# A change to a kernel

A Trainium2 kernel in raw Bass. Each change is traced through the code before it is run; then its result is given, and at the end why.

## The inputs

From the reference program:

~~~python
kernel_name = 'mk_decoder_preln_d1_seqx_r8_7b2801'
~~~

The reference program's inputs, by name, type and shape:

~~~text
x: float32 [128, 64, 128]
ctx_1024: float32 [128, 64, 128]
L0_attn_Wq: float32 [128, 128]
L0_attn_Wk: float32 [8, 128]
L0_attn_Wv: float32 [8, 128]
L0_xattn_Wi0: float32 [512, 256]
L0_xattn_Wh0: float32 [512, 128]
L0_xattn_bi0: float32 [512]
L0_xattn_bh0: float32 [512]
L0_xattn_Wi1: float32 [512, 128]
L0_xattn_Wh1: float32 [512, 128]
L0_xattn_bi1: float32 [512]
L0_xattn_bh1: float32 [512]
L0_xattn_Wq: float32 [128, 128]
L0_xattn_Wo: float32 [128, 256]
L0_xattn_bo: float32 [128]
L0_ffn_router_W: float32 [128, 8]
L0_ffn_router_b: float32 [8]
L0_ffn_W1: float32 [8, 128, 512]
L0_ffn_b1: float32 [8, 512]
L0_ffn_W2: float32 [8, 512, 128]
L0_ffn_b2: float32 [8, 128]
~~~

## The kernel

This version passes the check below. Parts that the changes do not touch are left out, as marked.

~~~python
from contextlib import ExitStack
import concourse.bass as bass
from concourse import mybir
F32 = mybir.dt.float32
F16 = mybir.dt.float16
BF16 = mybir.dt.bfloat16
I32 = mybir.dt.int32
U32 = mybir.dt.uint32
ALU = mybir.AluOpType
ACT = mybir.ActivationFunctionType
AX = mybir.AxisListType
P = 128
B, T, D = 128, 64, 128
NPAIR = B // 2
NH, DK = 16, 8
HG = 4
EPS = 1e-5
GB = B // 2
GP = GB // 2
NE, FF = 8, 512
FC = FF // P
WIDE = 512 // GP
SCORE = 3 * WIDE
PAD = (SCORE - 4) // 2
# ... lines 25 to 31 stand in the diff
NROWS = NE * REGION + NE * P
RING = 8
SLOTS = 4
HEAD = 8
TAIL = 4
WX0, WA0, WH0, WI1, WH1 = 0, 4, 8, 12, 16
def wait(eng, semaphore, value):
# ... lines 39 to 45 stand in the diff
        block_sems = []
        def sem(name):
            block_sems.append(nc.alloc_semaphore(name=name))
            return block_sems[-1]
        def clear_semaphores():
            nc.clear_and_free_semaphores(block_sems)
            nc.all_engine_barrier()
            block_sems.clear()
        def sbp(name, shape, dt=F32):
            return persist.enter_context(nc.sbuf_tensor(name, shape, dt))
        ident = sbp("ident", [P, P])
        ones = sbp("ones", [P, P])
        pm = sbp("pm", [P, 2])
        X = sbp("X", [P, NPAIR * D])
# ... lines 60 to 68 stand in the diff
        recurrence_ctx = ExitStack()
        def sbr(name, shape, dt=F32):
            return recurrence_ctx.enter_context(nc.sbuf_tensor(name, shape, dt))
        KH = sbr("KH", [P, 2, B * T], F16)
        VH = sbr("VH", [P, 2, NPAIR, D], F16)
        XT = sbr("XT", [P, 2, B, T], F16)
        WL = sbr("WL", [P, 20, 2, P], F16)
        WO2 = sbr("WO2", [P, 2, P], F16)
        BL = sbr("BL", [P, 2, 4 * P], BF16)
        onesb = sbr("onesb", [P, GB], BF16)
        II = sbr("II", [P, 64])
# ... lines 80 to 88 left out
        with ExitStack() as c1:
            def sb(name, shape, dt=F32):
                return c1.enter_context(nc.sbuf_tensor(name, shape, dt))
            def ps(name, shape, dt=F32):
                return c1.enter_context(nc.psum_tensor(name, shape, dt))
# ... lines 94 to 108 left out
            psA = ps("psA", [P, 2, 512])
            psV = ps("psV", [P, 2, 512])
            psS = ps("psS", [P, 512])
# ... lines 112 to 131 left out
            with nc.Block() as block:
                @block.sync
                def _(sync):
                    sync.dma_start(CT, ctxT).then_inc(s_ctx, 16)
                    sync.dma_start(xwq_sb[:, :], xwq).then_inc(s_wo, 16)
                    sync.dma_start(wo_sb[:, :, :], woT.rearrange("(a p) n -> p a n", a=2)).then_inc(s_wo, 16)
# ... lines 138 to 140 left out
                    sync.dma_start(bo_sb[:, :], bo.rearrange("(p a) -> p a", a=1)).then_inc(s_wo, 16)
# ... lines 142 to 144 left out
                def _(act):
# ... lines 146 to 155 left out
                    for blk in range(20):
                        col = (S0 if blk < 12 else S1) + (8 if blk % 4 == 2 else 0)
                        nc.scalar.activation(WL[:, blk, 0, :], wl32[:, blk * P:(blk + 1) * P], ACT.Copy,
                                             scale=sc[:, col:col + 1]).then_inc(a_w, 1)
                    nc.scalar.activation(WO2[:, 0, :], wo_sb[:, 1, :], ACT.Copy,
                                         scale=sc[:, SV:SV + 1]).then_inc(a_w, 1)
                    for c in range(16):
# ... lines 163 to 166 left out
                        nc.scalar.activation(VH[:, 0, 4 * c:4 * c + 4, :],
                                             psV[:, c % 2, :].rearrange("p (n d) -> p n d", d=D), ACT.Copy,
                                             scale=sc[:, SV:SV + 1]).then_inc(a_v, 1)
                @block.gpsimd
                def _(pool):
                    pool.memset(bb[:, :, :], 0.0).then_inc(s_bz, 1)
                    pool.memset(ident[:, :], 0.0).then_inc(s_const, 1)
# ... lines 174 to 188 left out
                def _(pe):
                    pe.wait_ge(s_const, 9)
                    pe.wait_ge(v_mx, 8)
                    nc.tensor.transpose(psS[0:8, 0:P], mx[:, :], ident[:, :]).then_inc(p_sc, 1)
# ... lines 193 to 195 left out
                    for c in range(16):
# ... lines 197 to 202 left out
                        for n in range(4):
                            mm = nc.tensor.matmul(psV[:, c % 2, n * P:(n + 1) * P],
                                                  CT[:, (4 * c + n) * P:(4 * c + n + 1) * P], wo_sb[:, 0, :],
                                                  start=True, stop=True)
                        mm.then_inc(p_v, 1)
                @block.vector
                def _(dve):
# ... lines 210 to 228 left out
                    nc.vector.tensor_scalar(dg[:, :], ident[0:8, 0:8], mxr[:, 0:1], None, ALU.mult).then_inc(v_sc, 1)
                    dve.wait_ge(p_sc, 2)
                    n = 2
                    def step(ins):
                        nonlocal n
                        n += 1
                        ins.then_inc(v_sc, 1)
                        dve.wait_ge(v_sc, n)
# ... lines 237 to 249 left out
                    nc.vector.tensor_reduce(pm[:, :], ident[:, :].rearrange("p (h k) -> p h k", h=2), AX.X,
                                            ALU.add).then_inc(v_pm, 1)
# ... lines 252 to 256 left out
                    nc.vector.tensor_reduce(par[:, 0:1], ident[0:64, 0:64:2], AX.X, ALU.add).then_inc(v_b, 1)
                    nc.vector.tensor_reduce(par[:, 1:2], ident[0:64, 1:64:2], AX.X, ALU.add).then_inc(v_b, 1)
# ... lines 259 to 264 left out
                    def step2(ins):
                        nonlocal n2
                        n2 += 1
                        ins.then_inc(v_b, 1)
# ... lines 269 to 281 left out
                    for blk in range(20):
                        col = (S0 if blk < 12 else S1) + (8 if blk % 4 == 2 else 0)
# ... lines 284 to 301 left out
        with ExitStack() as c2:
            def sb(name, shape, dt=F32):
                return c2.enter_context(nc.sbuf_tensor(name, shape, dt))
            def ps(name, shape, dt=F32):
                return c2.enter_context(nc.psum_tensor(name, shape, dt))
# ... lines 307 to 376 left out
            with nc.Block() as block:
                @block.tensor
                def _(pe):
                    pe.wait_ge(v_c, 5)
                    pe.wait_ge(v_w2, QA + 2)
                    def split3(out, w, x, first=0):
                        for k, (a, b) in enumerate(((0, 0), (1, 0), (0, 1))):
                            mm = nc.tensor.matmul(out, w(a), x(b), start=(k == 0), stop=(k == 2))
                        return mm
                    def scores(n, u):
                        for a in range(QA):
                            for b in range(2):
                                for g in range(4):
                                    mm = nc.tensor.matmul(
# ... lines 391 to 395 left out
                    def step(i, u):
# ... lines 397 to 407 left out
                        if has(i - 1):
# ... lines 409 to 413 left out
                            for k in range(4):
                                c0 = 256 + k % 2 * P
                                mm = nc.tensor.transpose(psSc[:, k // 2, c0:c0 + P], pv[:, k * P:(k + 1) * P], ident[:, :])
                            mm.then_inc(p_ot, 1)
                        if has(i):
                            pe.wait_ge(a_ex, i + 1)
                            for hp in range(8):
                                mm = nc.tensor.transpose(psT[:, hp // 4, (hp % 4) * P:(hp % 4 + 1) * P],
# ... lines 422 to 432 left out
                        if has(i + 1):
                            wait(pe, v_vb, i + 1)
                            for b in range(2):
                                for h in range(2):
                                    mm = split3(psK[64 * h:64 * h + 64, 2 * P + DK * b:2 * P + DK * (b + 1)],
# ... lines 438 to 441 left out
                        if has(i):
                            pe.wait_ge(v_vb, i + 1)
                            for half in range(2):
                                pe.wait_ge(a_pt, 2 * i + half + 1)
                                for w, c0 in ((VB[:, u, :, :, :], 0), (ob[:, :, :, :], 256)):
                                    for j in range(4):
                                        mm = nc.tensor.matmul(psT[32 * j:32 * j + 32, 0, c0 + half * P:c0 + (half + 1) * P],
# ... lines 449 to 462 left out
                    def step(i, u):
                        if has(i - 1):
                            n = i - 1
                            act.wait_ge(p_o, n + 1)
                            wait(act, p_ot, n)
                            nc.scalar.activation(pv[:, :], psT[:, 0, :], ACT.Copy).then_inc(a_o, 1)
                        if has(i + 2):
                            n = i + 2
                            act.wait_ge(p_xt, n + 1)
                            nc.scalar.activation(xh[:, u, 0, :], psK[:, 0:P], ACT.Copy, scale=S).then_inc(a_xh, 1)
                        if has(i):
                            wait(act, p_o, i)
                            for k in range(2):
                                act.wait_ge(p_pt, 2 * i + k + 1)
                                nc.scalar.activation(prT[:, 4 * k:4 * k + 4, :].rearrange("p n t -> p (n t)"),
                                                     psT[:, k, :], ACT.Copy).then_inc(a_pt, 1)
                        if has(i + 2):
                            n = i + 2
                            act.wait_ge(p_q, n + 1)
                            wait(act, v_qs, n)
                            nc.scalar.activation(hq[:, :], psQ[:, :], ACT.Copy, scale=lo[:, 0:1]).then_inc(a_hq, 1)
                            act.wait_ge(p_v, i + 3)
                            nc.scalar.activation(hk[:, :], psK[:, P:2 * P], ACT.Copy, scale=lo[:, 1:2]).then_inc(a_hq, 1)
                        if has(i + 1):
                            act.wait_ge(v_sub, i + 2)
                            pn = pr[:, 1 - u, :, :].rearrange("p h k -> p (h k)")
                            nc.scalar.activation(pn, pn, ACT.Exp, scale=s2[:, 3:4]).then_inc(a_ex, 1)
                    run_steps(act, step)
                @block.vector
                def _(dve):
# ... lines 493 to 535 left out
                    def step(i, u):
# ... lines 537 to 600 left out
                        if has(i - 1):
# ... lines 602 to 604 left out
                            nc.vector.tensor_tensor(xrow, xrow, yv[:, :, :].rearrange("p (g a) d -> p a g d", g=4),
                                                    ALU.add).then_inc(v_x1, 1)
# ... lines 607 to 610 left out
        with ExitStack() as c3:
            def sb(name, shape, dt=F32):
                return c3.enter_context(nc.sbuf_tensor(name, shape, dt))
# ... lines 614 to 617 left out
            psX = c3.enter_context(nc.psum_tensor("psX", [P, 2, 512], F32))
# ... lines 619 to 628 left out
            with nc.Block() as block:
# ... lines 630 to 634 left out
                def _(pe):
                    for c in range(NC4):
                        if c >= 2:
                            pe.wait_ge(v_xt, c - 1)
                        for n in range(4):
                            pe.wait_ge(v_xn, 4 * c + n + 1)
                            mm = nc.tensor.transpose(psX[:, c % 2, n * P:(n + 1) * P], xn[:, (4 * c + n) % 8, :], ident[:, :])
                        mm.then_inc(p_xt, 1)
# ... lines 643 to 653 left out
                def _(dve):
# ... lines 655 to 657 left out
                    nc.vector.tensor_scalar(sd[:, :], mv[:, :, 1], EPS, None, ALU.add).then_inc(v_st3z, 1)
# ... lines 659 to 675 left out
        with ExitStack() as c4:
            def sb(name, shape, dt=F32):
                return c4.enter_context(nc.sbuf_tensor(name, shape, dt))
# ... lines 679 to 684 left out
            for g in range(2):
# ... lines 686 to 706 left out
                ps = lambda n: c4.enter_context(nc.psum_tensor(f"{n}_{t}", [P, 512], F32))
# ... lines 708 to 739 left out
            psF = c4.enter_context(nc.psum_tensor("psF", [P, 512], F32))
            x1r = sb("x1r", [P, SLOTS, D])
            TOK = sb("TOK", [P, SLOTS, ROW])
            XN = sb("XN", [P, D])
# ... lines 744 to 752 left out
            rowno = sb("rowno", [P, T], I32)
# ... lines 754 to 777 left out
            cnti = sb("cnti", [P, NE], I32)
            unit = sb("unit", [P, NE])
            end = sb("end", [P, NE])
            tilestart = sb("tilestart", [P, NT])
            past = sb("past", [P, NT, NE])
            tex = sb("tex", [P, NT])
            rowf = sb("rowf", [P, NT])
            lasti = sb("lasti", [P, NE], I32)
# ... lines 786 to 788 left out
            d_w = sem("d_w")
# ... lines 790 to 817 left out
            def live(n):
                return not isinstance(n, int) or 0 <= n < T
            def run_steps(eng, first_half, step, turn):
# ... lines 821 to 823 left out
                with nc.Fori(HEAD, T - TAIL - turn + 1, turn, engines=[eng.engine], hint_back_edge=True) as t:
                    for k in range(turn):
                        step(t + k, (HEAD + k) % SLOTS)
                for t in range(T - TAIL, T + 4):
                    step(t, t % SLOTS)
            def run_halves(half, eng, turn):
                def step(t, m):
                    if not isinstance(t, int) or t < T - 1:
                        half(G[1], G[0], t, t, t, m)
                        half(G[0], G[1], t + 1, t, t, m)
                    elif t == T - 1:
                        half(G[1], G[0], t, t, t, m)
                        half(None, G[1], None, t, t, m)
                    else:
                        half(None, None, None, None, t, m, 0)
                        half(None, None, None, None, t, m, 1)
                run_steps(eng, lambda: half(G[0], None, 0, None, None, None, None), step, turn)
            with nc.Block() as block:
                @block.sync
                def _(sync):
                    sync.dma_start(rw_sb[:, :], rw).then_inc(d_rw, 16)
                    sync.dma_start(rb_sb[:, :], rb.rearrange("(a n) -> a n", a=1).broadcast_to([P, NE])).then_inc(d_rw, 16)
                    def load(n, u):
                        wait(sync, v_x2, n - SLOTS + 1)
                        sync.dma_start(x1r[:, u, :], x1_dram[:, bass.ds(n, 1), :].rearrange("b t d -> b (t d)")).then_inc(d_x1[u], 16)
                    for n in range(SLOTS):
                        load(n, n)
# ... lines 851 to 857 stand in the diff
                    with sync.Fori(SLOTS, T - SLOTS + 1, SLOTS) as n:
                        for u in range(SLOTS):
                            load(n + u, u)
                    sync.wait_ge(v_last, 1)
                    for e in range(NE // 2):
                        row = sync.value_load(lasti[0:1, e:e + 1], min_val=0, max_val=NROWS - P)
                        sync.dma_start(xs_dram[bass.ds(row, P), :], zt[:, :]).then_inc(d_z, 16)
                    sync.wait_ge(d_w, 48)
                    sync.wait_ge(d_z, 16 * 2 * NE)
                    for u in range(SLOTS):
                        sync.wait_ge(d_sc[u], 16 * (T // SLOTS))
                @block.tensor
                def _(pe):
                    pe.wait_ge(s_zero, 18)
                    def gates(q, layer, blk, mov, parts=((0, 0), (1, 0), (0, 1))):
                        for j in range(4):
                            for w, m in parts:
                                mm = nc.tensor.matmul(q.z[layer][:, j * GB:(j + 1) * GB], WL[:, blk + j, w, :],
                                                      mov[m], start=False, stop=False, skip_group_check=True)
                        return mm
# ... lines 878 to 882 left out
                    def bias(q, layer):
# ... lines 884 to 886 left out
                    def early0h(q):
                        bias(q, 0)
# ... lines 889 to 892 left out
                    def early1(q):
                        bias(q, 1)
                        gates(q, 1, WH1, [q.h[1][:, 0:GB, k] for k in range(2)])
                    def turn_a(n):
# ... lines 897 to 899 left out
                        nc.tensor.transpose(psE[:, 0:P], A32[:, :], ident[:, :]).then_inc(p_e1, 1)
                    def turn_xn(n):
                        pe.wait_ge(v_xn, n + 1)
                        pe.wait_ge(v_x2, n + 2) if live(n + 1) else None
                        nc.tensor.transpose(psE[:, 0:P], XN[:, :], ident[:, :]).then_inc(p_e2, 1)
                    def ranks(t):
                        wait(pe, a_lr, t - 3)
                        if live(t - 4):
# ... lines 908 to 910 left out
                            mm = nc.tensor.matmul(psF[:, NE:2 * NE], ones16[:, :], acc[:, :], start=False, stop=True)
                        if live(t - 3):
                            mm = nc.tensor.matmul(psF[:, 0:NE], onesb128[:, :], rbw[:, :], start=True, stop=False)
                        elif live(t - 4):
                            mm.then_inc(p_lr, 1)
# ... lines 916 to 921 left out
                    def half(L, A, lt, at, t, m, odd=-1):
                        odd = A.g if A else odd
                        last = isinstance(at, int) and at == T - 1
                        def scores(n0, n1):
                            for n in range(n0, n1):
                                pair = A.g * GP + n
                                for k in range(2):
                                    mm = nc.tensor.matmul(A.S[:, WIDE * n:WIDE * n + streamed(n)],
# ... lines 930 to 932 left out
                            return mm
# ... lines 934 to 938 left out
                        if A:
# ... lines 940 to 943 left out
                            for k in range(2):
                                mm = nc.tensor.matmul(A.S[0:64, 0:64], A.sm[:, :, k], II[:, :],
                                                      start=(k == 0), stop=(k == 1))
                            mm.then_inc(A.s_st, 1)
# ... lines 948 to 956 left out
                        if A:
                            pe.wait_ge(A.s_pe, at + 1)
                            nc.tensor.transpose(A.S[:, 128:256], A.pe[:, :], ident[:, :]).then_inc(A.s_pt, 1)
# ... lines 960 to 971 left out
                        if A:
                            pe.wait_ge(A.s_pm, 2 * at + 2)
                            for n in range(GP):
                                pair = A.g * GP + n
                                for k in range(2):
                                    mm = nc.tensor.matmul(A.M[:, WIDE * n:WIDE * (n + 1)], VH[:, k, pair, :],
                                                          A.pm[:, 2 * n:2 * n + WIDE // 2, :].rearrange("p b k -> p (b k)"),
                                                          start=False, stop=False, skip_group_check=True)
                            mm.then_inc(A.s_mx, 1)
# ... lines 981 to 988 left out
                    pe.wait_ge(g_acc, T)
                    pe.wait_ge(a_lr, T + 1)
                    nc.tensor.matmul(psF[:, 0:NE], ones16[:, :], acc[:, :], start=True, stop=True).then_inc(p_lr, 1)
                @block.scalar
                def _(act):
                    def half(L, A, lt, at, t, m, odd=-1):
# ... lines 995 to 999 left out
                        def out_gate(l):
                            act.wait_ge(L.s_tg[l], lt + 1)
                            nc.scalar.activation(L.os[l][:, :], L.gt[l][:, 3, :], ACT.Copy, scale=S / 2,
                                                 bias=S / 2).then_inc(L.s_os[l], 1)
# ... lines 1004 to 1043 left out
                    for e in range(NE // 2, NE):
                        row = act.value_load(lasti[0:1, e:e + 1], min_val=0, max_val=NROWS - P)
                        act.dma_start(xs_dram[bass.ds(row, P), :], zt[:, :]).then_inc(d_z, 16)
                @block.gpsimd
                def _(pool):
# ... lines 1049 to 1053 left out
                    pool.iota(rowno[:, :], pattern=[[1, T]], base=0, channel_multiplier=T).then_inc(g_c, 1)
                    for e in range(NE):
                        pool.memset(wgt[:, e:e + 1], float(NE - e)).then_inc(g_c, 1)
                        pool.memset(acc[:, e:e + 1], float(e * (REGION // P))).then_inc(g_c, 1)
# ... lines 1058 to 1061 left out
                    pool.memset(zt[:, AT_ROW:].bitcast(I32), NOWHERE).then_inc(g_c, 1)
# ... lines 1063 to 1080 left out
                    def rstd(n):
# ... lines 1082 to 1084 left out
                        pool.tensor_scalar(ve[:, :], mv[:, 1:2], EPS, None, ALU.add).then_inc(g_r, 1)
# ... lines 1086 to 1091 left out
                        pool.tensor_scalar(yu[:, :], yu[:, :], vh[:, 0:1], 1.5, ALU.mult, ALU.add).then_inc(g_r, 1)
                        after(k + 5)
                        pool.tensor_tensor(rs[:, :], yr[:, :], yu[:, :], ALU.mult).then_inc(g_rs, 1)
                    def place(n, u):
# ... lines 1096 to 1099 left out
                        pool.tensor_tensor(w4[:, :], w8[:, 0:4], w8[:, 4:8], ALU.add).then_inc(g_pl, 1)
                        ready(g_pl, k + 2)
                        pool.tensor_tensor(w2s[:, :], w4[:, 0:2], w4[:, 2:4], ALU.add).then_inc(g_pl, 1)
                        ready(g_pl, k + 3)
                        pool.tensor_scalar(slot[:, u:u + 1], w2s[:, 0:1], w2s[:, 1:2], -1.0, ALU.add, ALU.mult).then_inc(g_pl, 1)
                        pool.tensor_tensor(acc[:, :], acc[:, :], one[:, :], ALU.add).then_inc(g_acc, 1)
# ... lines 1106 to 1111 left out
                    def copy_xn(n, u):
                        ready(v_xn, n + 1)
                        pool.tensor_copy(TOK[:, u, 0:D], XN[:, :]).then_inc(g_xn, 1)
                        pool.tensor_copy(TOK[:, u, AT_ROW:].bitcast(I32), rowno[:, bass.ds(n, 1)]).then_inc(g_xn, 1)
# ... lines 1116 to 1134 left out
                def _(dve):
                    dve.wait_ge(s_zero, 18)
                    for e in range(NE):
                        dve.memset(first[:, e:e + 1], float(e * REGION)).then_inc(v_c, 1)
                    dve.memset(tilestart[:, :], float(P)).then_inc(v_c, 1)
# ... lines 1140 to 1142 left out
                    def bias_step(ins):
                        nonlocal nb
                        nb += 1
                        ins.then_inc(v_rb, 1)
# ... lines 1147 to 1155 left out
                    def add_x1(n, u):
# ... lines 1157 to 1159 left out
                        nc.vector.tensor_tensor(TOK[:, u, AT_X2:AT_GATE], psE[:, 0:P], x1r[:, u, :], ALU.add).then_inc(v_x2, 1)
# ... lines 1161 to 1186 left out
                    def place(n, u):
# ... lines 1188 to 1191 left out
                        nc.vector.tensor_tensor(acc[:, :], acc[:, :], one[:, :], ALU.add).then_inc(g_acc, 1)
                        dve.wait_ge(g_pl, 4 * n + 1)
                        nc.vector.tensor_reduce(w4[:, 0:1], w8[:, :], AX.X, ALU.add, negate=True).then_inc(g_pl, 1)
# ... lines 1195 to 1199 left out
                    def half(L, A, lt, at, t, m, odd=-1):
                        odd = A.g if A else odd
                        def cell(l):
                            dve.wait_ge(L.s_tg[l], lt + 1)
                            nc.vector.scalar_tensor_tensor(L.u[l][:, 0, :], L.gt[l][:, 1, :], 1.0, L.c[l][:, :],
                                                           ALU.add, ALU.mult).then_inc(L.s_uv[l], 1)
                            nc.vector.scalar_tensor_tensor(L.u[l][:, 1, :], L.gt[l][:, 0, :], 1.0, L.gt[l][:, 2, :],
                                                           ALU.add, ALU.mult).then_inc(L.s_uv[l], 1)
                            dve.wait_ge(L.s_uv[l], 2 * lt + 2)
                            nc.vector.scalar_tensor_tensor(L.c[l][:, :], L.u[l][:, 0, :], 0.5, L.u[l][:, 1, :],
                                                           ALU.mult, ALU.add).then_inc(L.s_c[l], 1)
                        def hidden(l):
                            dve.wait_ge(L.s_tc[l], lt + 1)
                            dve.wait_ge(L.s_os[l], lt + 1)
                            nc.vector.tensor_tensor(L.h[l][:, 0:GB, 0], L.os[l][:, :], L.tc[l][:, :],
                                                    ALU.mult).then_inc(L.s_h[l], 1)
                            nc.vector.tensor_tensor(L.h32[l][:, :], L.os[l][:, :], L.tc[l][:, :],
                                                    ALU.mult).then_inc(L.s_h32[l], 1)
# ... lines 1218 to 1227 left out
                        if odd == 1:
                            if isinstance(t, int) and t >= T and live(t - 4):
# ... lines 1230 to 1242 left out
                        if L:
                            hidden(0)
# ... lines 1245 to 1249 left out
                        if A:
                            dve.wait_ge(A.s_r, at + 1)
                            nc.vector.scalar_tensor_tensor(
                                A.pe[0:64, :].rearrange("p (h s) -> p h s", h=2),
                                A.p[:, :].unsqueeze(1).broadcast_to([64, 2, 64]), A.r[:, 0:1], pmask[:, :, :],
# ... lines 1255 to 1269 left out
                        if L:
                            hidden(1)
                            hidden_low(1)
                        if A:
                            dve.wait_ge(A.s_mx, at + 1)
                            nc.vector.tensor_reduce(A.ar[:, :].rearrange("p (n b) -> p n b", b=2), A.Mv,
                                                    AX.X, ALU.add).then_inc(A.s_ar, 1)
# ... lines 1277 to 1284 left out
                    def step(ins):
                        nonlocal k
                        k += 1
                        ins.then_inc(v_r, 1)
                        dve.wait_ge(v_r, k)
                    def tables():
                        dve.wait_ge(v_c, NE + 2)
                        dve.wait_ge(p_lr, T + 2)
                        step(nc.vector.tensor_copy(base[:, :], psF[:, 0:NE]))
                        nc.vector.tensor_copy(lasti[:, :], base[:, :]).then_inc(v_last, 1)
                        step(nc.vector.tensor_tensor(cnt[:, :], base[:, :], first[:, :], ALU.subtract))
                        step(nc.vector.tensor_scalar(cnt[:, :], cnt[:, :], float(P - 1), None, ALU.add))
                        step(nc.vector.tensor_copy(cnti[:, :], cnt[:, :]))
                        step(nc.vector.tensor_scalar(cnti[:, :], cnti[:, :], -P, None, ALU.bitwise_and))
                        step(nc.vector.tensor_copy(cnt[:, :], cnti[:, :]))
                        step(nc.vector.tensor_tensor_scan(end[:, :], unit[:, :], cnt[:, :], 0.0, ALU.mult, ALU.add))
                        step(nc.vector.tensor_scalar(cnt[:, :], cnt[:, :], -1.0, float(REGION), ALU.mult, ALU.add))
                        step(nc.vector.tensor_tensor_scan(tilestart[:, :], ones[:, 0:NT], tilestart[:, :], -float(P),
                                                          ALU.mult, ALU.add))
# ... lines 1304 to 1312 stand in the diff
                        nc.vector.tensor_tensor(rtab[:, :], rowf[:, :], tilestart[:, :], ALU.add).then_inc(v_tab, 1)
                    tables()
        recurrence_ctx.close()
        clear_semaphores()
        with ExitStack() as c5:
            def sb(name, shape, dt=F32):
                return c5.enter_context(nc.sbuf_tensor(name, shape, dt))
            def ps(name, shape, dt=F32):
# ... lines 1321 to 1343 stand in the diff
            g_go = sem("g_go")
# ... lines 1345 to 1359 stand in the diff
                @block.sync
                def _(sync):
                    def load(j, u):
# ... lines 1363 to 1369 stand in the diff
                            sync.dma_start(b2_sb[:, :], b2.rearrange("(a e) f -> a (e f)", a=1).broadcast_to([P, NE * D])).then_inc(s_wf, 16)
                    run_tiles(sync, step)
                    for u in range(4):
                        sync.wait_ge(d_ys[u], 4 * NT)
                @block.gpsimd
                def _(pool):
                    last_row = pool.to_reg(B * T - 1)
                    def store(j, u):
                        pool.wait_ge(v_ys, j + 1)
                        pool.sem_inc(g_go, 1)
# ... lines 1380 to 1386 stand in the diff
                @block.tensor
                def _(pe):
                    def turn(j, u):
# ... lines 1390 to 1464 stand in the diff
                        wait(dve, d_ys[u % 4], 4 * (j - u % 4))
# ... lines 1466 to 1478 stand in the diff
    import numpy as np
    import concourse.bacc as bacc
    from concourse.bass_utils import run_bass_kernel_spmd
    g = {k: np.asarray(v) for k, v in inputs.items()}
    c = np.ascontiguousarray
    ctx = g["ctx_1024"]
    arrays = {
        "x": g["x"], "ctxT": c(ctx.transpose(2, 0, 1).reshape(D, B * T)),
        "wqT": c(g["L0_attn_Wq"].T), "wkT": c(g["L0_attn_Wk"].T), "wvT": c(g["L0_attn_Wv"].T),
        "wi0T": c(g["L0_xattn_Wi0"].T), "wh0T": c(g["L0_xattn_Wh0"].T),
        "bi0": g["L0_xattn_bi0"], "bh0": g["L0_xattn_bh0"],
        "wi1T": c(g["L0_xattn_Wi1"].T), "wh1T": c(g["L0_xattn_Wh1"].T),
# ... lines 1491 to 1497 stand in the diff
    aps = {}
    feed = {}
    for name, a in arrays.items():
        a = c(a)
        feed[f"in_{name}"] = a
        aps[name] = nc.dram_tensor(f"in_{name}", a.shape, mybir.dt.from_np(a.dtype), kind="ExternalInput").ap()
    o = nc.dram_tensor("out_0", [B, T, D], F32, kind="ExternalOutput").ap()
    decoder_kernel(nc, out=o, **aps)
    r = run_bass_kernel_spmd(nc, [feed], core_ids=[0])
    return r.results[0]["out_0"]
~~~

## The check

Each version is built for the chip and then run in the instruction-level simulator with its race detector on. The run must end, and the outputs must be finite and agree with the reference within bounds. A version can fail by a data race, a semaphore race, a deadlock, NaN or inf, wrong values, a read of memory that it has not written, or a refusal by the build. The simulator fills memory that was never written with NaN and refuses most reads of bytes that still belong to an earlier tile.

## Change 1, to the kernel above

~~~diff
--- before.py
+++ after.py
@@ -25,7 +25,7 @@
 PADM = (WIDE - 4) // 2
 NSPLIT = 24
 S = 4096.0
-NT = B * T // P + NE
+NT = B * T // P + NE - 1
 AT_X2, AT_GATE, AT_ROW, ROW = D, 2 * D, 2 * D + 1, 2 * D + 2
 NOWHERE = 2 * B * T
 REGION = B * T + P
@@ -39,7 +39,7 @@
     if not (isinstance(value, int) and value <= 0):
         eng.wait_ge(semaphore, value)
 def decoder_kernel(nc, x, ctxT, wqT, wkT, wvT, wi0T, wh0T, bi0, bh0, wi1T, wh1T, bi1, bh1,
-                   xwq, woT, bo, rw, rb, w1, b1, w2, b2, out):
+                   xwq, woT, bo, rw, rb, w1, b1T, w2, b2, out):
     x1_dram = nc.dram_tensor("x1_scratch", [B, T, D], F32, kind="Internal").ap()
     xs_dram = nc.dram_tensor("sorted_x", [NROWS, ROW], F32, kind="Internal").ap()
     with ExitStack() as persist:
@@ -60,9 +60,9 @@
         Xp = X[:, :].rearrange("p (n d) -> p n d", d=D)
         w1_sb = X[:, 0:NE * FF]
         w2_sb = X[:, NE * FF:]
-        etab = sbp("etab", [P, 2, NT], I32)
+        etab = sbp("etab", [P, NT], I32)
         rtab = sbp("rtab", [P, NT], I32)
-        b1_sb = sbp("b1_sb", [P, NE * FF])
+        b1_sb = sbp("b1_sb", [P, NE * FC])
         s_const = sem("s_const")
         x1_st = sbp("x1_st", [P, NPAIR, 6])
         x1_stf = x1_st[:, :, :].rearrange("p n k -> p (n k)")
@@ -851,7 +851,7 @@
                     sync.dma_start(w1_sb.rearrange("p (e f) -> p e f", e=NE), w1.rearrange("e p f -> p e f")).then_inc(d_w, 16)
                     sync.dma_start(w2_sb.rearrange("p (e c n) -> p e c n", e=NE, c=FC),
                                    w2.rearrange("e (c p) n -> p e c n", p=P)).then_inc(d_w, 16)
-                    sync.dma_start(b1_sb[:, :], b1.rearrange("(a e) f -> a (e f)", a=1).broadcast_to([P, NE * FF])).then_inc(d_w, 16)
+                    sync.dma_start(b1_sb[:, :], b1T).then_inc(d_w, 16)
                     sync.wait_ge(g_c, 2 + 6 + 2 * NE)
                     for e in range(NE):
                         sync.dma_start(xs_dram[NE * REGION + e * P:NE * REGION + (e + 1) * P, :], zt[:, :]).then_inc(d_z, 16)
@@ -1304,9 +1304,7 @@
                         step(nc.vector.tensor_tensor(past[:, :, :], tilestart[:, :].unsqueeze(2).broadcast_to([P, NT, NE]),
                                                      end[:, :].unsqueeze(1).broadcast_to([P, NT, NE]), ALU.is_ge))
                         step(nc.vector.tensor_reduce(tex[:, :], past[:, :, :], AX.X, ALU.add))
-                        step(nc.vector.tensor_scalar(tex[:, :], tex[:, :], float(NE - 1), None, ALU.min))
-                        step(nc.vector.tensor_scalar(etab[:, 0, :], tex[:, :], float(FF), None, ALU.mult))
-                        step(nc.vector.tensor_scalar(etab[:, 1, :], tex[:, :], float(D), None, ALU.mult))
+                        step(nc.vector.tensor_scalar(etab[:, :], tex[:, :], float(NE - 1), None, ALU.min))
                         step(nc.vector.tensor_tensor(past[:, :, :], past[:, :, :],
                                                      cnt[:, :].unsqueeze(1).broadcast_to([P, NT, NE]), ALU.mult))
                         step(nc.vector.tensor_reduce(rowf[:, :], past[:, :, :], AX.X, ALU.add))
@@ -1321,23 +1319,24 @@
                 return c5.enter_context(nc.psum_tensor(name, shape, dt))
             b2_sb = sb("b2_sb", [P, NE * D])
             xgT = sb("xgT", [P, 2, P])
-            hb = sb("hb", [P, 2, FF])
+            w1_e = sb("w1_e", [P, 2, FF])
             hT = sb("hT", [P, 2, FC, P])
             xr = sb("xr", [P, RING, ROW])
             yb = sb("yb", [P, 2, D])
             ys = sb("ys", [P, 4, D])
             psX = ps("psX5", [P, 2, 512])
-            psH = ps("psH", [P, 2, 512])
-            psHT = ps("psHT", [P, 2, 512])
+            psHa = ps("psHa", [P, 2, 512])
+            psHv = ps("psHv", [P, 2, 512])
             psY = ps("psY", [P, 2, 512])
             s_wf = sem("s_wf")
             d_x = [sem(f"d_x{u}") for u in range(RING)]
             p_xt = sem("p_xt5")
             a_xt = sem("a_xt5")
-            p_h = sem("p_h")
-            v_hb = sem("v_hb")
-            p_ht = sem("p_ht")
+            v_w1 = sem("v_w1")
+            p_ha = sem("p_ha")
+            p_hv = sem("p_hv")
             a_ht = sem("a_ht")
+            v_ht = sem("v_ht")
             p_y = sem("p_y")
             v_ys = sem("v_ys")
             v_yb = sem("v_yb")
@@ -1345,15 +1344,17 @@
             d_ys = [sem(f"d_ys{u}") for u in range(4)]
             out_rows = out.rearrange("b t d -> (b t) d")
             def run_tiles(eng, step):
-                head = RING + 6
+                head = RING + 5
                 for j in range(head):
-                    step(j, j % RING)
+                    step(j, j % RING, j == 0)
                 body = (NT - 2 - head) // RING * RING
-                with eng.Fori(head, head + body - RING + 1, RING) as j:
+                with nc.Fori(head, head + body - RING + 1, RING, engines=[eng.engine], hint_back_edge=True) as j:
                     for k in range(RING):
-                        step(j + k, (head + k) % RING)
+                        step(j + k, (head + k) % RING, k == 0)
                 for j in range(head + body, NT + 1):
-                    step(j, j % RING)
+                    step(j, j % RING, j == head + body)
+            def expert(eng, j):
+                return eng.value_load(etab[0:1, bass.ds(j, 1)], min_val=0, max_val=NE - 1)
             def tile(j):
                 return not isinstance(j, int) or 0 <= j < NT
             with nc.Block() as block:
@@ -1363,7 +1364,7 @@
                         row = sync.value_load(rtab[0:1, bass.ds(j, 1)], min_val=0, max_val=NROWS - P)
                         wait(sync, d_ys[u % 4], 4 * (j - u % 4) - 16)
                         sync.dma_start(xr[:, u, :], xs_dram[bass.ds(row, P), :]).then_inc(d_x[u], 16)
-                    def step(j, u):
+                    def step(j, u, fresh):
                         if tile(j):
                             load(j, u)
                         if isinstance(j, int) and j == 1:
@@ -1380,7 +1381,7 @@
                         pool.indirect_dma_start(out_rows, bass.IndirectOffsetOnAxis(
                             xr[:, u, AT_ROW:].bitcast(U32), 0), ys[:, u % 4, :], None,
                             bounds_check=last_row, oob_is_err=False).then_inc(d_ys[u % 4], 16)
-                    def step(j, u):
+                    def step(j, u, fresh):
                         if tile(j):
                             store(j, u)
                     run_tiles(pool, step)
@@ -1390,75 +1391,76 @@
                         pe.wait_ge(d_x[u], 2 * (j - u) + 16)
                         wait(pe, a_xt, j - 1)
                         nc.tensor.transpose(psX[:, u % 2, 0:P], xr[:, u, 0:D], ident[:, :]).then_inc(p_xt, 1)
-                    def first_column(j):
-                        return pe.value_load(etab[0:1, 0, bass.ds(j, 1)], min_val=0, max_val=(NE - 1) * FF)
-                    def hidden(j, u, col):
+                    def hidden(j, u):
                         pe.wait_ge(a_xt, j + 1)
-                        wait(pe, v_hb, j - 1)
-                        nc.tensor.matmul(psH[:, u, :], xgT[:, u, :], w1_sb[:, bass.ds(col, FF)],
-                                         start=True, stop=True).then_inc(p_h, 1)
-                    def turn_hidden(j, u):
-                        pe.wait_ge(v_hb, j + 1)
+                        pe.wait_ge(v_w1, j + 1)
                         wait(pe, a_ht, j - 1)
+                        wait(pe, v_ht, j - 1)
                         for c in range(FC):
-                            mm = nc.tensor.transpose(psHT[:, u, c * P:(c + 1) * P], hb[:, u, c * P:(c + 1) * P], ident[:, :])
-                        mm.then_inc(p_ht, 1)
-                    def output(j, u, col):
+                            h = psHa[:, u, c * P:(c + 1) * P] if c < FC - 1 else psHv[:, u, 0:P]
+                            mm = nc.tensor.matmul(h, w1_e[:, u, c * P:(c + 1) * P], xgT[:, u, :], start=True, stop=True)
+                            if c == FC - 2:
+                                mm.then_inc(p_ha, 1)
+                        mm.then_inc(p_hv, 1)
+                    def output(j, u, e):
                         pe.wait_ge(a_ht, j + 1)
+                        pe.wait_ge(v_ht, j + 1)
                         wait(pe, v_yb, j - 1)
                         for c in range(FC):
-                            mm = nc.tensor.matmul(psY[:, u, 0:P], hT[:, u, c, :], w2_sb[:, bass.ds(col + c * P, P)],
+                            mm = nc.tensor.matmul(psY[:, u, 0:P], hT[:, u, c, :], w2_sb[:, bass.ds(e * FF + c * P, P)],
                                                   start=(c == 0), stop=(c == FC - 1))
                         mm.then_inc(p_y, 1)
                     turn(0, 0)
-                    hidden(0, 0, first_column(0))
                     turn(1, 1)
-                    def step(j, u8):
+                    hidden(0, 0)
+                    def step(j, u8, fresh):
                         u = u8 % 2
-                        if tile(j + 1):
-                            next_col = first_column(j + 1)
-                        if tile(j - 1):
-                            before_col = first_column(j - 1)
                         if tile(j + 2):
                             turn(j + 2, (u8 + 2) % RING)
-                        if tile(j):
-                            turn_hidden(j, u)
                         if tile(j + 1):
-                            hidden(j + 1, 1 - u, next_col)
+                            hidden(j + 1, 1 - u)
                         if tile(j - 1):
-                            output(j - 1, 1 - u, before_col)
+                            output(j - 1, 1 - u, expert(pe, j - 1))
                     run_tiles(pe, step)
                 @block.scalar
                 def _(act):
                     def turned(j, u):
                         act.wait_ge(p_xt, j + 1)
-                        wait(act, p_h, j - 1)
+                        wait(act, p_hv, j - 1)
                         nc.scalar.activation(xgT[:, u, :], psX[:, u, 0:P], ACT.Copy).then_inc(a_xt, 1)
-                    def relu(j, u):
-                        act.wait_ge(p_ht, j + 1)
+                    def relu(j, u, e):
+                        act.wait_ge(p_ha, j + 1)
                         wait(act, p_y, j - 1)
-                        nc.scalar.activation(hT[:, u, :, :].rearrange("p c n -> p (c n)"), psHT[:, u, :],
-                                             ACT.Relu).then_inc(a_ht, 1)
+                        for c in range(FC - 1):
+                            ins = nc.scalar.activation(hT[:, u, c, :], psHa[:, u, c * P:(c + 1) * P], ACT.Relu,
+                                                       bias=b1_sb[:, bass.ds(e * FC + c, 1)])
+                        ins.then_inc(a_ht, 1)
                     turned(0, 0)
                     turned(1, 1)
-                    def step(j, u8):
+                    relu(0, 0, expert(act, 0))
+                    def step(j, u8, fresh):
                         u = u8 % 2
+                        if tile(j + 1):
+                            e = expert(act, j + 1)
                         if tile(j + 2):
                             turned(j + 2, u)
-                        if tile(j):
-                            relu(j, u)
+                        if tile(j + 1):
+                            relu(j + 1, 1 - u, e)
                     run_tiles(act, step)
                 @block.vector
                 def _(dve):
-                    def add_b1(j, u):
-                        col = dve.value_load(etab[0:1, 0, bass.ds(j, 1)], min_val=0, max_val=(NE - 1) * FF)
-                        dve.wait_ge(p_h, j + 1)
-                        wait(dve, p_ht, j - 1)
-                        nc.vector.tensor_tensor(hb[:, u, :], psH[:, u, :], b1_sb[:, bass.ds(col, FF)], ALU.add).then_inc(v_hb, 1)
-                    def add_b2(j, u):
-                        col = dve.value_load(etab[0:1, 1, bass.ds(j, 1)], min_val=0, max_val=(NE - 1) * D)
+                    def weights(j, u, e):
+                        wait(dve, p_hv, j - 1)
+                        nc.vector.tensor_copy(w1_e[:, u, :], w1_sb[:, bass.ds(e * FF, FF)]).then_inc(v_w1, 1)
+                    def relu(j, u, e):
+                        c = FC - 1
+                        dve.wait_ge(p_hv, j + 1)
+                        wait(dve, p_y, j - 1)
+                        nc.vector.tensor_scalar(hT[:, u, c, :], psHv[:, u, 0:P], b1_sb[:, bass.ds(e * FC + c, 1)], 0.0,
+                                                ALU.add, ALU.max).then_inc(v_ht, 1)
+                    def add_b2(j, u, e):
                         dve.wait_ge(p_y, j + 1)
-                        nc.vector.tensor_tensor(yb[:, u % 2, :], psY[:, u % 2, 0:P], b2_sb[:, bass.ds(col, D)], ALU.add).then_inc(v_yb, 1)
+                        nc.vector.tensor_tensor(yb[:, u % 2, :], psY[:, u % 2, 0:P], b2_sb[:, bass.ds(e * D, D)], ALU.add).then_inc(v_yb, 1)
                     def finish(j, u):
                         dve.wait_ge(v_yb, j + 1)
                         dve.wait_ge(d_x[u], 2 * (j - u) + 16)
@@ -1466,13 +1468,26 @@
                         nc.vector.scalar_tensor_tensor(ys[:, u % 4, :], yb[:, u % 2, :], xr[:, u, AT_GATE:AT_GATE + 1],
                                                        xr[:, u, AT_X2:AT_GATE], ALU.mult, ALU.add).then_inc(v_ys, 1)
                     dve.wait_ge(s_wf, 16)
-                    add_b1(0, 0)
-                    def tile_step(j, u8):
+                    of = {0: expert(dve, 0), 1: expert(dve, 1)}
+                    weights(0, 0, of[0])
+                    weights(1, 1, of[1])
+                    relu(0, 0, of[0])
+                    def tile_step(j, u8, fresh):
                         u = u8 % 2
+                        k = u8
+                        if fresh and not (isinstance(j, int) and j == 0):
+                            of[(k - 1) % RING] = expert(dve, j - 1)
+                            if tile(j):
+                                of[k] = expert(dve, j)
+                            if tile(j + 1):
+                                of[(k + 1) % RING] = expert(dve, j + 1)
+                        if tile(j + 2):
+                            of[(k + 2) % RING] = expert(dve, j + 2)
+                            weights(j + 2, u, of[(k + 2) % RING])
                         if tile(j + 1):
-                            add_b1(j + 1, 1 - u)
+                            relu(j + 1, 1 - u, of[(k + 1) % RING])
                         if tile(j - 1):
-                            add_b2(j - 1, 1 - u)
+                            add_b2(j - 1, 1 - u, of[(k - 1) % RING])
                             finish(j - 1, (u8 + RING - 1) % RING)
                     run_tiles(dve, tile_step)
 def kernel(**inputs):
@@ -1491,7 +1506,7 @@
         "bi1": g["L0_xattn_bi1"], "bh1": g["L0_xattn_bh1"],
         "xwq": g["L0_xattn_Wq"], "woT": c(g["L0_xattn_Wo"].T), "bo": g["L0_xattn_bo"],
         "rw": g["L0_ffn_router_W"], "rb": g["L0_ffn_router_b"],
-        "w1": g["L0_ffn_W1"], "b1": g["L0_ffn_b1"],
+        "w1": g["L0_ffn_W1"], "b1T": c(g["L0_ffn_b1"].reshape(NE * FC, P).T),
         "w2": g["L0_ffn_W2"], "b2": g["L0_ffn_b2"],
     }
     nc = bacc.Bacc("TRN2", target_bir_lowering=False, num_devices=1)
~~~

### Trace

1. The diff, in order.
- `NT` goes from 64 + 8 = 72 to 71. It sizes `etab`, `rtab`, `tilestart`, `past`, `tex` and `rowf`, bounds `tile(j)`, and appears in `run_tiles` and in sync's closing wait.
- The argument `b1` becomes `b1T`.
- `etab` becomes `[P, NT]`, and `b1_sb` becomes `[P, NE * FC]` = [128, 32].
- The b1 DMA becomes a plain load on `d_w`.
- `tables()` writes the clamped expert index to `etab` and drops two scaled rows.
- In c5, `hb` gives way to `w1_e` (same size). `psH`/`psHT` give way to `psHa`/`psHv`. New semaphores are `v_w1`, `p_ha`, `p_hv`, `v_ht`.
- `run_tiles` has head 13, a `fresh` flag, and `nc.Fori` with engines. `expert()` is added.
- The sync and pool steps take `fresh`.
- The tensor, scalar and vector bodies are rewritten: hidden is produced transposed, and relu is split between ScalarE and VectorE.
- The host passes `b1T` as reshape(32, 128).T.

2. Are 71 tiles enough? The sum of ceil(c_e/128) over 8 experts with total 8192 is at most (8192 + 8·127)/128 = 71.9, so at most 71. The reduced table covers every distribution.

3. `run_tiles`: head = 8 + 5 = 13. body = (71 − 2 − 13)//8·8 = 56. The loop runs j = 13, 21, ..., 61 (end 62, exclusive), seven trips covering 13..68. The tail is 69, 70, 71. Slots in the loop are (13 + k) % 8, so 5 at j = 13. The largest `j + 2` inside the loop is 70, a valid tile. In the tail, `tile(71)` is false for lookahead, and j = 71 handles only tile 70. The coverage is exact.

4. b1 layout: `b1T` column e·4 + c holds chunk c of expert e with ff on partitions. `b1_sb[:, bass.ds(e * FC + c, 1)]` is that [P, 1] operand, fp32. The load is one of the three on `d_w`, and sync waits `d_w` for 48 before the earlier block ends. The bytes are there before c5.

5. Expert table: `step(nc.vector.tensor_scalar(etab[:, :], tex[:, :], float(NE - 1), None, ALU.min))` writes every column, 0..70, in the block before c5. `past` is still multiplied afterwards and is not affected. The expert index is at most 7, which matches `max_val=NE - 1`.

6. Arithmetic: `matmul(h, w1_e[:, u, c*P:...], xgT[:, u, :])` gives w1 chunk transposed times x transposed, [ff, token]. Relu with a per-partition bias gives `hT[:, u, c, :]`. The output matmul uses it as stationary with `w2_sb` at e·512 + c·128, and the w2 layout (e c n) agrees. Each hidden matmul is a complete start/stop group, so clearing the bank's bits harms nothing.

7. PSUM: four tensors of two banks each, 8 banks. Does ScalarE read `psHa[:, u]` while TensorE writes it? `p_ha` comes at c = 2, the last write to that bank. The c = 3 matmul goes to `psHv`, another bank. The next write to bank u, `hidden(j)`, waits `a_ht` and `v_ht` for j − 1, so both reads of tile j − 2 are finished. The Trainium skill's PSUM page asks for separation by bank and quadrant; these waits give it. Three activations with one increment on the last: ScalarE's queue is strict FIFO on that engine, so the last one's completion covers the others.

8. SBUF reuse on two slots:
- `w1_e[u]`: `weights(j)` waits `p_hv` ≥ j − 1, so hidden(j − 2) is finished.
- `xgT[u]`: `turned(j)` waits `p_hv` ≥ j − 1, the same reader.
- `hT[u]`: both relus wait `p_y` ≥ j − 1, so output(j − 2) is finished.
- `psX[u]`: `turn(j)` waits `a_xt` ≥ j − 1.
- `psY[u]`: `output(j)` waits `v_yb` ≥ j − 1.
All of these close.

9. Start-up cycle? PE: turn(0), turn(1), then hidden(0) waiting `a_xt` 1 and `v_w1` 1. ACT: turned(0), turned(1), relu(0) waiting `p_ha` 1. DVE: weights(0), weights(1), relu(0) waiting `p_hv` 1. At step j = 20, PE does turn(22) on `a_xt` 21, hidden(21) on `a_xt` 22, `v_w1` 22, `a_ht` 20 and `v_ht` 20. DVE's weights(21) ran in its step 19. DVE's relu(21) waits `p_hv` 22 and `p_y` 20; output(19) follows hidden(21) in the same PE step and gives 20. There is no cycle in the body.

10. VectorE's `of` map: on entry to the loop j = 13, k = 5, `fresh` reloads of[4], of[5], of[6], and of[7] comes from j + 2. At k = 6 the step reads of[7] and of[5], both set. At j = 69 of[4], of[5], of[6] are reloaded. No value from before the loop is used.

11. The DMA counts with `NT` = 71. Each `store` increments `d_ys[u % 4]` by 16, once per tile. Sync's `load` at j waits 4·(j − u%4) − 16: for j = 11, u = 3, that is 4·(11 − 3) − 16 = 16, one store (tile 3), correct. DVE's wait of 4·(j − u%4) at j = 7 is 16, also tile 3. Both are relative and do not depend on `NT`.

12. Sync then ends with `for u in range(4): sync.wait_ge(d_ys[u], 4 * NT)`, a line the diff does not touch. With 72 tiles it was 288 = 18·16 for each of four semaphores. With 71 it is 284. How many stores per semaphore?
- u = 0: tiles 0..68, 18 stores, 288.
- u = 1: tiles 1..69, 18 stores, 288.
- u = 2: tiles 2..70, 18 stores, 288.
- u = 3: tiles 3..67, 17 stores, 272.
Does any other increment reach `d_ys[3]`? Tile 71 would be the eighteenth, but pool guards with `if tile(j): store(j, u)` and 71 < 71 is false. The printed increment on `d_ys` is only the one in `store`. So 272 is final and the wait for 284 is never met.

13. Could something fail before? The removed `p_h`, `v_hb` and `p_ht` have no waits left in the printed new code. SBUF shrinks, by about 16 KiB per partition through `b1_sb`. Operands are legal: the `tensor_scalar` in `relu` has one PSUM tensor input, and the copy is SBUF to SBUF. No earlier fault appears.

14. Weighing: the rewritten pipeline closes on its waits, and the values agree. The one fault is the closing drain, where 71 tiles do not divide by four slots: `d_ys[3]` stops at 272 while sync waits for 284. It holds on every schedule and for any data. The forecast is that sync never leaves the last block and the run hangs.

Verdict before the run: it deadlocks (chance of passing: 3 in 100).

### Result

The version failed with a semaphore race.

~~~text
SemaphoreRace: SP (I-12494) waits for semaphore $120 d_ys0 >= 284, which can be met part-way through Pool (I-12564) (incremented it to 272), Pool (I-12584) (incremented it to 288): on hardware the wait may pass before all of it has landed.
~~~

## Trying a fix

Step 12 found the line: `4 * NT` is 284. The message stops at `d_ys0`, whose increments to 272 (I-12564) and 288 (I-12584) straddle 284, before `d_ys[3]` can starve at 272. This repair gives each semaphore its own whole store count.

~~~diff
--- before.py
+++ after.py
@@ -1372,5 +1372,5 @@
                     run_tiles(sync, step)
                     for u in range(4):
-                        sync.wait_ge(d_ys[u], 4 * NT)
+                        sync.wait_ge(d_ys[u], 16 * ((NT - u + 3) // 4))
                 @block.gpsimd
                 def _(pool):
~~~

For `u` of 0, 1 and 2 the wait becomes 288, and for 3 it becomes 272: exactly 18, 18, 18 and 17 stores of 16 each. Every wait is a final total, so none passes part-way or starves. No space or register is added. What remains is a second fault in the rewritten pipeline that the early stop hid; the trace's waits on `p_hv`, `a_ht`, `v_ht` and `p_y` make that unlikely. Chance of passing: 88 in 100.

The patched version passed the check.

The run confirms that the four totals, 288, 288, 288 and 272, are met and that no fault hidden behind the race stops the check; it was not run on a chip. The patch cures the fault: each wait now covers all the stores on its semaphore. It gives up no overlap and no part of the change.

## Why change 1 failed

The Trainium skill's DMA page decides it: only the full 16 means that all of a DMA's data has landed. Before the change, 72 tiles split evenly over four slots, so `4 * NT` was a whole number of stores on each semaphore.

On a chip (not run), SWDGE posts the 16 increments separately, so the wait does not prove that the last rows have all landed. By the code, the wait on `d_ys[3]` would then never end.

The trace in hindsight. Step 12 found the right line and the right counts but asked only whether each total reaches 284. It listed 288 for u = 0 and let it go as satisfied. It never asked whether 284 is a multiple of 16; 284 = 17·16 + 12, so u = 0, 1 and 2 each wait part-way through their last store.

The loop `for u in range(4)` reaches `d_ys[0]` first, so the race is met before the starved wait on `d_ys[3]`. Step 13's "No earlier fault appears" is therefore false. Step 14 ranked only the hang, calling it "The one fault". The hang is real in the code but second; the patched version has neither fault.

Step 7 took the completion of three activations under one increment from ScalarE's strict FIFO queue. A FIFO queue gives the order in which instructions are taken up; the order in which their writes land is a further claim. The passing run shows only that the checker accepts it.

To carry over. When a tile count changes, recompute every DMA wait derived from it per semaphore: with 16 per DMA, the target must be 16 times the number of DMAs that the wait has to cover, and for a closing drain that is all the DMAs the semaphore really gets. Test each wait both for a target inside one DMA's 16, which is a race, and for a target above the final total, which is a hang, and take the waits in program order.
